# A change to a kernel

A Trainium2 kernel in raw Bass. Each change is traced through the code before it is run; then its result is given, and at the end why.

## The inputs

From the reference program:

~~~python
kernel_name = 'mk_gps_d2_gnn_r8_f0ffe3'
~~~

The reference program's inputs, by name, type and shape:

~~~text
x: float32 [3125, 512]
src: int32 [53125]
dst: int32 [53125]
edge_attr_32: float32 [53125, 32]
edge_attr_4: float32 [53125, 4]
L0_gnn_Wk: float32 [512, 512]
L0_gnn_bk: float32 [512]
L0_gnn_Wq: float32 [512, 512]
L0_gnn_bq: float32 [512]
L0_gnn_Wv: float32 [512, 512]
L0_gnn_bv: float32 [512]
L0_gnn_Wff: float32 [512, 512]
L0_gnn_bff: float32 [512]
L0_mix_qkv_w: float32 [1536, 512]
L0_mix_qkv_b: float32 [1536]
L0_mix_out_w: float32 [512, 512]
L0_mix_out_b: float32 [512]
L0_mix_ln_gamma: float32 [512]
L0_mix_ln_beta: float32 [512]
L0_ffn_Wg: float32 [512, 8]
L0_ffn_bg: float32 [8]
L0_ffn_W1: float32 [8, 512, 256]
L0_ffn_b1: float32 [8, 256]
L0_ffn_W2: float32 [8, 256, 512]
L0_ffn_b2: float32 [8, 512]
L1_gnn_W_pre0: float32 [128, 128]
L1_gnn_b_pre0: float32 [128]
L1_gnn_W_pre1: float32 [128, 128]
L1_gnn_W_nd0: float32 [128, 128]
L1_gnn_b_nd0: float32 [128]
L1_gnn_W_nd1: float32 [128, 128]
L1_gnn_W_g1: float32 [256, 256]
L1_gnn_b_g1: float32 [256]
L1_gnn_W_g2: float32 [256, 256]
L1_gnn_b_g2: float32 [256]
L1_gnn_W_f1: float32 [32, 32]
L1_gnn_W_f2: float32 [32, 512]
L1_gnn_W_s1: float32 [384, 32]
L1_gnn_W_s2: float32 [32, 512]
L1_gnn_W_o0: float32 [128, 128]
L1_gnn_b_o0: float32 [128]
L1_gnn_W_o1: float32 [128, 128]
L1_mix_W_qkv: float32 [1536, 512]
L1_mix_W_proj: float32 [512, 512]
L1_mix_b_proj: float32 [512]
L1_ffn_Wg: float32 [512, 16]
L1_ffn_bg: float32 [16]
L1_ffn_We: float32 [16, 512, 512]
L1_ffn_be: float32 [16, 512]
~~~

## The kernel

This version passes the check below. Parts that the changes do not touch are left out, as marked.

~~~python
from contextlib import ExitStack
import concourse.bass as bass
from concourse import mybir
F32 = mybir.dt.float32
I32 = mybir.dt.int32
BF16 = mybir.dt.bfloat16
F16 = mybir.dt.float16
ALU = mybir.AluOpType
ACT = mybir.ActivationFunctionType
AX = mybir.AxisListType.X
RMAX = bass.bass_isa.ReduceOp.max
P = 128
N = 3125
D = 512
NT = -(-N // P)
NP = NT * P
E = 53125
EU = 16
ET = -(-E // (P * EU)) * EU
# ... lines 20 to 31 left out
XO = -(-XS // 4) * 4
HID = 32
STATS = 7
ST = (ET * P + NT * (P - 1)) // P
SB = 20
SN = ST // SB
SQ = SB // 4
SS = SB // 2
EP = -(-ST // EU)
# ... lines 41 to 48 left out
def need(eng, sem, value):
    if isinstance(value, int) and value <= 0:
        return
    eng.wait_ge(sem, value)
# ... lines 53 to 60 left out
class Stage:
# ... lines 62 to 71 left out
    def sb(self, name, shape, dt=F32):
        return self.ctx.enter_context(self.nc.sbuf_tensor(f"{self.name}_{name}", shape, dt))
    def ps(self, name, shape, dt=F32):
        return self.ctx.enter_context(self.nc.psum_tensor(f"{self.name}_{name}", shape, dt))
# ... lines 76 to 90 left out
def norm_factors(vec, s_step, at, keep, tmp, eps=1e-5):
# ... lines 92 to 102 left out
def put_chunk(pool, io, keep, rec, s_rec, s_put, first, i, count):
    def load(j):
        need(pool, s_put[j % 3], 16 * PUT * (j // 3))
        cols = slice(PUT * (first + j), PUT * (first + j + 1))
# ... lines 107 to 112 left out
    for k in range(PUT):
        col = PUT * (first + i) + k
        pool.indirect_dma_start(
            io["slots1"], bass.IndirectOffsetOnAxis(ap=keep.row1[:, col:col + 1], axis=0), rec[:, i % 3, k, :], None,
# ... lines 117 to 120 left out
def load_consts(nc, io, keep):
    with Stage(nc, "consts") as s:
        tmp = s.sb("tmp", [P, 2, NT])
        s_c, s_st, s_v, s_r = (s.sem(n) for n in ("consts", "stats", "steps", "powers"))
        s_x = [s.sem(f"x{b}") for b in range(NB)]
        with nc.Block() as block:
# ... lines 127 to 130 left out
                xv = io["x"].rearrange("(t p) f -> p t f", p=P)
                for b in range(NB):
                    sp.dma_start(keep.X[:, U * b:U * (b + 1), :], xv[:, U * b:U * (b + 1), :]).then_inc(s_x[b], 16)
                sp.wait_ge(s_c, 32)
            @block.vector
            def _(vec):
                for n in range(NT):
                    vec.wait_ge(s_x[n // U], 16)
                    ins = vec.bn_stats(keep.stats[:, n, :], keep.X[:, n, :])
                ins.then_inc(s_st, 1)
                vec.wait_ge(s_st, 1)
                at = norm_factors(vec, s_v, 0, keep, tmp)
                vec.wait_ge(s_v, at)
                vec.tensor_scalar(tmp[:, 1, :], keep.rstd[:], 1e-5, None, ALU.subtract).then_inc(s_v, 1)
                vec.wait_ge(s_r, 1)
                vec.reciprocal(keep.rstd[:], keep.rstd[:]).then_inc(s_v, 1)
                vec.wait_ge(s_v, at + 2)
                vec.tensor_tensor(tmp[:, 1, :], tmp[:, 1, :], keep.rstd[:], ALU.mult).then_inc(s_v, 1)
                vec.wait_ge(s_v, at + 3)
                vec.tensor_tensor(tmp[:, 1, :], tmp[:, 1, :], keep.rstd[:], ALU.mult).then_inc(s_v, 1)
# ... lines 151 to 160 left out
def sort_keys(vec, s_k, s_key, s_cnt, sort):
# ... lines 162 to 202 left out
        at = 14 + 3 * c
# ... lines 204 to 210 left out
    def rows():
        at = 14 + 3 * SORT_C
        vec.wait_ge(s_k, at)
        vec.tensor_copy(sort.hi[:], sort.pos[:]).then_inc(s_k, 1)
        vec.wait_ge(s_k, at + 1)
        vec.tensor_scalar(sort.lane[:], sort.hi[:], P - 1, None, ALU.bitwise_and).then_inc(s_k, 1)
        vec.tensor_scalar(sort.hi[:], sort.hi[:], -P, None, ALU.bitwise_and).then_inc(s_k, 1)
        vec.wait_ge(s_k, at + 3)
        vec.tensor_scalar(sort.pos[:], sort.lane[:], float(ST), None, ALU.mult).then_inc(s_k, 1)
        vec.wait_ge(s_k, at + 4)
        vec.scalar_tensor_tensor(sort.row[:], sort.hi[:], 1.0 / P, sort.pos[:], ALU.mult, ALU.add).then_inc(s_k, 1)
    def owners():
        at = 14 + 3 * SORT_C + 5
        vec.wait_ge(s_k, at)
        vec.tensor_scalar(sort.start[:], sort.start[:], 1.0 / P, None, ALU.mult).then_inc(s_k, 1)
        vec.wait_ge(s_k, at + 1)
        span = [1, ST, NT]
        vec.tensor_tensor(sort.reached[0:1], sort.tiles[0:1].unsqueeze(2).broadcast_to(span),
                          sort.start[0:1].unsqueeze(1).broadcast_to(span), ALU.is_ge).then_inc(s_k, 1)
        vec.wait_ge(s_k, at + 2)
        vec.tensor_reduce(sort.owner[0:1], sort.reached[0:1], AX, ALU.add).then_inc(s_k, 1)
        vec.wait_ge(s_k, at + 3)
        vec.tensor_scalar(sort.owner_of[0:1], sort.owner[0:1], -1.0, None, ALU.add).then_inc(s_k, 1)
    return member, rank, totals, bases, place, rows, owners
def front0(nc, io, keep):
    with Stage(nc, "f0") as s:
# ... lines 237 to 243 left out
        rows, xin = s.sb("rows", [P, 3, D]), s.sb("xin", [P, 2, D])
        y, e, v = s.sb("y", [P, 2, D]), s.sb("e", [P, 2, D]), s.sb("v", [P, D])
        loc_l = s.sb("loc_l", [ST // 4, 4, P], BF16)
# ... lines 247 to 252 left out
        sort.loads, sort.owner_of = 48, keep.owner
# ... lines 254 to 256 left out
        sort1.member, sort1.rank, sort1.work, sort1.tiles, sort1.owner, sort1.reached = (
            sort.member, sort.rank, sort.work, sort.tiles, sort.owner, sort.reached)
# ... lines 259 to 262 left out
        acc = [s.ps(f"acc{k}", [P, D]) for k in range(3)]
        pkv, pks, pcnt = s.ps("pkv", [P, D]), s.ps("pks", [P, D]), s.ps("pcnt", [P, D])
        s_w, s_wm = [s.sem(f"weights{k}") for k in range(3)], [s.sem(f"mixer_weights{k}") for k in range(3)]
# ... lines 266 to 274 left out
        s_slot, s_loc, s_turn, s_line_out, s_q_in, s_loc_l = (s.sem(n) for n in (
# ... lines 276 to 281 left out
        with nc.Block() as block:
            @block.sync
            def _(sp):
# ... lines 285 to 298 left out
                def tables(i):
                    for j in range(U):
# ... lines 301 to 303 left out
                        for w in range(3):
                            sp.wait_ge(s_rows, 3 * n + w + 1)
                            sp.dma_start(io["att_rows"][w][bass.ds(n * P, P), :], rows[:, w, :]).then_inc(s_store[w], 16)
                passes(sp, NB, tables)
                for w in range(3):
                    sp.wait_ge(s_mm, 3 * (NT - 1) + w + 1)
                    sp.dma_start(W[:, :, D * w:D * (w + 1)],
                                 io["w_mix0"][:, D * w:D * (w + 1)].rearrange("(c p) n -> p c n", p=P)).then_inc(s_wm[w], 16)
# ... lines 312 to 321 left out
                def queries(i):
                    rows = io["att_rows"][0].rearrange("(t p) f -> p t f", p=P)[:, U * i:U * (i + 1), :]
                    sp.dma_start(keep.Q[:, U * i:U * (i + 1), :], rows).then_inc(s_q_in, 16)
# ... lines 325 to 342 left out
            def _(pool):
# ... lines 344 to 347 left out
                def body(b):
                    for h in range(2):
                        need(pool, s_put[h], 16 * EH * b)
                        pool.tensor_copy(row_now[:, h, :], sort.row[:, bass.ds(EU * b + EH * h, EH)])
                        pool.tensor_copy(rec_now[:, h, :, :], sort.rec[:, bass.ds(EU * b + EH * h, EH), :]).then_inc(s_now, 1)
# ... lines 353 to 360 left out
            def _(vec):
# ... lines 362 to 366 left out
                def norms(n):
                    need(vec, s_tp, 2 * n)
                    need(vec, s_res, n)
                    vec.tensor_scalar(xn[:], keep.X[:, n, :], keep.mean[:, bass.ds(n, 1)],
                                      keep.rstd[:, bass.ds(n, 1)], ALU.subtract, ALU.mult).then_inc(s_xn, 1)
                    vec.wait_ge(s_xn, n + 1)
                    vec.tensor_scalar(xh[:], xn[:], keep.rstd2[:, bass.ds(n, 1)], None, ALU.mult).then_inc(s_xh, 1)
                    vec.tensor_tensor(keep.X[:, n, :], keep.X[:, n, :], xn[:], ALU.add).then_inc(s_res, 1)
                def order(n, steps):
                    member, rank, totals, bases, place, placed, owners = steps
# ... lines 377 to 393 left out
                def tables(i):
                    for j in range(U):
# ... lines 396 to 404 left out
                        for w in range(3):
                            vec.wait_ge(s_mm, 3 * n + w + 1)
                            need(vec, s_store[w], 16 * n)
                            vec.tensor_tensor(rows[:, w, :], acc[w][:], bias[:, w, :], ALU.add).then_inc(s_rows, 1)
# ... lines 409 to 411 left out
                def mix_sums(b):
# ... lines 413 to 419 left out
                    vec.tensor_tensor(y[:, 1, :], acc[1][:], bkv[:, 0, :], ALU.add).then_inc(s_y, 1)
                def mix_values(b):
                    vec.wait_ge(s_mix, 3 * b + 3)
                    vec.tensor_tensor(v[:], acc[2][:], bkv[:, 1, :], ALU.add).then_inc(s_v, 1)
# ... lines 424 to 446 left out
                vec.tensor_copy(keep.loc[:], keep.slot[:, :, 1]).then_inc(s_loc, 1)
                vec.wait_ge(s_loc, 1)
            @block.scalar
            def _(act):
                act.wait_ge(s_gb, 32)
                def tables(i):
                    for j in range(U):
# ... lines 454 to 456 left out
                        act.activation(xnT[:, (0, 1, 0, 1, 2)[j], :], tpn[:], ACT.Copy).then_inc(s_xT, 1)
# ... lines 458 to 480 left out
                act.activation(loc_l[:], tph[0:ST // 4, :].rearrange("c (k p) -> c k p", k=4), ACT.Copy).then_inc(s_loc_l, 1)
            @block.tensor
            def _(pe):
# ... lines 484 to 527 left out
                def queries(b, k, i):
                    pe.wait_ge(s_x[k], 16 * (i + 1))
                    if isinstance(b, int) and b == 0:
                        pe.wait_ge(s_wm[0], 16)
# ... lines 532 to 537 left out
                def row_product(b, k, w, s_read, count):
                    need(pe, s_read, count)
                    if isinstance(b, int) and b == 0:
                        pe.wait_ge(s_wm[w], 16)
# ... lines 542 to 569 left out
                pe.wait_ge(s_loc, 1)
# ... lines 571 to 573 left out
def owned(nc, engine, keep, b):
    regs = []
    for j in range(SQ):
        _, four = nc.values_load_multi_w_load_instructions(
            keep.owner[0:1, bass.ds(SB * b + 4 * j, 4)], engines=[engine], min_val=0, max_val=NT - 1,
            skip_runtime_bounds_check_because="each owner counts the starts of 25 blocks that a tile has reached, less one, and the first starts at 0")
        regs.extend(four)
    return regs
def scores0(nc, io, keep):
    with Stage(nc, "s0") as s:
# ... lines 584 to 586 left out
        away, same = s.sb("away", [P, 2, D]), s.sb("same", [P, SQ, D])
# ... lines 588 to 595 left out
        s_bc, s_away, s_same, s_mm, s_prod, s_att = (s.sem(n) for n in (
            "destinations", "distances", "same", "expanded", "edge_products", "scores"))
        with nc.Block() as block:
            @block.sync
            def _(sp):
                sp.dma_start(neg[:], io["neg"][:, :]).then_inc(s_neg, 16)
                lines = io["loc_l"].rearrange("(q a) p -> q (a p)", a=4)
                def body(b):
                    for j in range(SQ):
                        need(sp, s_bc, SQ * (b - 1) + j + 1)
                        sp.dma_start(line[:, j, :], lines[bass.ds(SQ * b + j, 1), :]).then_inc(s_line[j], 16)
# ... lines 607 to 622 left out
            def _(vec):
                vec.memset(ones1[:], 1.0).then_inc(s_const, 1)
                def product(b, k):
# ... lines 626 to 628 left out
                    vec.tensor_tensor(krow[:, k % SS, :], pq[k % 5][:], krow[:, k % SS, :], ALU.mult).then_inc(s_prod, 1)
# ... lines 630 to 665 left out
            def _(pe):
# ... lines 667 to 681 left out
                def body(b):
                    node = owned(nc, mybir.EngineType.PE, keep, b)
# ... lines 684 to 715 left out
def messages0(nc, io, keep):
    with Stage(nc, "m0") as s:
# ... lines 718 to 720 left out
        away, same = s.sb("away", [P, 2, 4, P]), s.sb("same", [P, SQ, 4, P])
        pm = [s.ps(f"pm{k}", [P, 2 * D]) for k in range(4)]
# ... lines 723 to 726 left out
        s_away, s_same, s_msg, s_mm, s_add = (s.sem(n) for n in ("distances", "same", "messages", "products", "added"))
        with nc.Block() as block:
# ... lines 729 to 746 left out
            def _(vec):
                vec.memset(keep.acc[:], 0.0).then_inc(s_clear, 1)
                vec.wait_ge(s_clear, 1)
                def message(b, k):
                    t = SB * b + k
                    vec.wait_ge(s_g[k % SS], 16 * (2 * b + k // SS + 1))
                    rows = by_head(vrow[:, k % SS, :])
                    weights = keep.att[:, bass.ds(t, 1), :].rearrange("p t h -> p (t h)")
                    vec.tensor_tensor(rows, rows, over_head(weights), ALU.mult).then_inc(s_msg, 1)
                def add(t, k, node):
                    vec.wait_ge(s_mm, t + 1)
                    need(vec, s_add, t)
                    vec.tensor_tensor(keep.acc[:, node, :], keep.acc[:, node, :], pm[k % 4][:, 0:ACCW], ALU.add).then_inc(s_add, 1)
                message(0, 0)
                message(0, 1)
                def body(b):
                    node = owned(nc, mybir.EngineType.DVE, keep, b)
# ... lines 764 to 817 left out
def merge0(nc, io, keep):
    with Stage(nc, "g0") as s:
# ... lines 820 to 827 left out
        s_st, s_sm, s_agg, s_o, s_po, s_ta, s_to, s_aT, s_oT, s_mm, s_x = (s.sem(n) for n in (
# ... lines 829 to 876 left out
                def add(i, j):
                    n = U * i + j
                    vec.wait_ge(s_mm, n + 1)
                    vec.wait_ge(s_res, n + 1)
                    vec.tensor_tensor(keep.X[:, n, :], keep.X[:, n, :], pout[j % 2][:], ALU.add).then_inc(s_x, 1)
                    vec.wait_ge(s_x, n + 1)
                    vec.bn_stats(keep.stats[:, n, :], keep.X[:, n, :])
# ... lines 884 to 963 left out
def gates0(nc, io, keep):
    with Stage(nc, "r0") as s:
        RING, HOT = 2 * U, 4
# ... lines 967 to 981 left out
        padded, rows = s.sb("padded", [P, NX0], I32), s.sb("rows", [P, 2, NT], I32)
        pos, row, tile = (s.sb(n, [P, 2, NT]) for n in ("pos", "row", "tile"))
        reached, owner = s.sb("reached", [1, XO, NX0]), s.sb("owner", [1, XO])
# ... lines 985 to 994 left out
        s_row = [s.sem(f"row_out{k}") for k in range(RING)]
        s_rec, s_put = ([s.sem(f"{n}{r}") for r in range(3)] for n in ("records_in", "records_put"))
        with nc.Block() as block:
# ... lines 998 to 1130 left out
            def _(act):
                act.wait_ge(s_w, 48)
                for i in range(NB):
                    for j in range(U):
                        act.wait_ge(s_tp, U * i + j + 1)
                        need(act, s_l, 2 * (i - 1))
                        act.activation(xT[:, i % 2, :, P * j:P * (j + 1)], tp[j][:].rearrange("p (c n) -> p c n", c=KC),
                                       ACT.Copy).then_inc(s_xT, 1)
# ... lines 1139 to 1177 left out
def expert_regs(nc, engine, keep, n):
    _, four = nc.values_load_multi_w_load_instructions(
        keep.expert_of[0:1, n:n + 4], engines=[engine], min_val=0, max_val=NX0 - 1,
        skip_runtime_bounds_check_because="each owner counts the starts of 8 experts that a tile has reached, less one, and the first starts at 0")
    return four
def experts0(nc, io, keep):
    with Stage(nc, "e0") as s:
# ... lines 1185 to 1189 left out
        tp, py = ([s.ps(f"{n}{k}", [P, D]) for k in range(2)] for n in ("tp", "py"))
        ph, tg = ([s.ps(f"{n}{k}", [P, D]) for k in range(2)] for n in ("ph", "tg"))
        s_x, s_out, s_back = ([s.sem(f"{n}{k}") for k in range(r)] for n, r in (("gathered", RX), ("row_out", RY), ("row_back", RG)))
        s_tp, s_xT, s_h, s_pre, s_hid, s_tg, s_hT, s_mm, s_y, s_a0, s_a1 = (s.sem(n) for n in (
            "transposed", "xT", "hidden", "biased", "gelus", "gelusT", "hT", "products", "rows", "first_added", "second_added"))
        with nc.Block() as block:
# ... lines 1196 to 1219 left out
            def _(vec):
                expert = []
                def first(n):
                    if n % 4 == 0:
                        expert.extend(expert_regs(nc, mybir.EngineType.DVE, keep, n))
                    vec.wait_ge(s_h, n + 1)
# ... lines 1226 to 1236 left out
                def add(n, k):
                    q = 2 * n + k
                    vec.wait_ge(s_back[q % RG], 16 * (q // RG + 1))
                    if k == 1:
                        vec.wait_ge(s_a0, n + 1)
                    vec.scalar_tensor_tensor(keep.X[:, n, :], back[:, q % RG, :], keep.gates[:, k, n:n + 1], keep.X[:, n, :],
                                             ALU.mult, ALU.add).then_inc(s_a1 if k else s_a0, 1)
# ... lines 1244 to 1252 left out
            def _(act):
                def turned(n):
                    act.wait_ge(s_tp, n + 1)
                    need(act, s_h, n - 1)
                    act.activation(xT[:, n % 2, :], tp[n % 2][:], ACT.Copy).then_inc(s_xT, 1)
                def gelu(n):
                    act.wait_ge(s_pre, n + 1)
                    need(act, s_tg, n - 1)
                    act.activation(hid[:, n % 2, :], pre[:, n % 2, :], ACT.Gelu_apprx_tanh).then_inc(s_hid, 1)
                def hiddenT(n):
                    act.wait_ge(s_tg, n + 1)
                    need(act, s_mm, n - 1)
                    act.activation(hT[:, n % 2, :], tg[n % 2][:, 0:QF], ACT.Copy).then_inc(s_hT, 1)
# ... lines 1266 to 1274 left out
            def _(pe):
# ... lines 1276 to 1283 left out
                def hidden(n):
# ... lines 1285 to 1291 left out
                    ins.then_inc(s_h, 1)
                def turn_hidden(n):
                    pe.wait_ge(s_hid, n + 1)
# ... lines 1295 to 1316 left out
def tables1(nc, io, keep):
    with Stage(nc, "t1") as s:
# ... lines 1319 to 1335 left out
        s_sq, s_n1, s_g1, s_g1T, s_g2, s_g2T, s_x1, s_nd, s_row = (s.sem(n) for n in (
# ... lines 1337 to 1341 left out
        with nc.Block() as block:
            @block.sync
            def _(sp):
# ... lines 1345 to 1351 left out
                def body(i):
# ... lines 1353 to 1356 left out
                    sp.dma_start(by_d[:, bass.ds(U * i, U), :], drow[:]).then_inc(s_rout, 16)
                    sp.wait_ge(s_prow, U * (i + 1))
                    sp.wait_ge(s_row, U * (i + 1))
                    sp.dma_start(by_s[:, bass.ds(U * i, U), :], srow[:]).then_inc(s_rout, 16)
# ... lines 1361 to 1372 left out
            def _(vec):
                def body(i):
                    for j in range(U):
# ... lines 1376 to 1378 left out
                        vec.tensor_scalar(xn[:, j, :], keep.X[:, n, :], keep.mean[:, bass.ds(n, 1)],
                                          keep.rstd[:, bass.ds(n, 1)], ALU.subtract, ALU.mult).then_inc(s_xn, 1)
# ... lines 1381 to 1397 left out
                    for j in range(U):
                        vec.wait_ge(s_nd, U * i + j + 1)
                        vec.tensor_tensor(srow[:, j, 3 * P:4 * P], pr[j % 2][:, 0:P], b_nd0[:], ALU.add)
                        vec.tensor_copy(srow[:, j, 4 * P:SW], pr[j % 2][:, P:D]).then_inc(s_row, 1)
                passes(vec, NB, body)
            @block.scalar
            def _(act):
# ... lines 1405 to 1409 left out
                def body(i):
                    need(act, s_xout, 16 * U * i)
                    need(act, s_x1, i)
                    for j in range(U):
                        n = U * i + j
                        act.wait_ge(s_tp, n + 1)
                        act.activation(xT[:, :, P * j:P * (j + 1)], tp[j % 2][:].rearrange("p (c n) -> p c n", c=KC),
                                       ACT.Copy).then_inc(s_xT, 1)
# ... lines 1418 to 1423 left out
                    for j in range(U):
                        act.wait_ge(s_pr, U * i + j + 1)
                        act.activation(drow[:, j, :], pr[j % 2][:, 0:DW], ACT.Copy).then_inc(s_drow, 1)
# ... lines 1427 to 1438 left out
            def _(pe):
                def body(i):
# ... lines 1441 to 1479 left out
                    for j in range(U):
                        n = U * i + j
                        if j >= 2:
                            pe.wait_ge(s_row, n - 1)
# ... lines 1484 to 1489 left out
def mixer1(nc, io, keep):
    with Stage(nc, "x1") as s:
        BANKS = 5
# ... lines 1493 to 1497 left out
        acc = [s.ps(f"acc{k}", [P, D]) for k in range(BANKS)]
# ... lines 1499 to 1503 left out
        s_mm, s_q, s_k, s_v, s_kv, s_end = (s.sem(n) for n in ("products", "queries", "keys", "values", "kv", "blocks"))
        rec = s.sb("rec", [P, 3, PUT, RW])
        s_rec, s_put = ([s.sem(f"{n}{r}") for r in range(3)] for n in ("records_in", "records_put"))
        with nc.Block() as block:
# ... lines 1508 to 1533 left out
            def _(vec):
                vec.memset(ones[:], 1.0).then_inc(s_const, 1)
                vec.memset(zeros[:], 0.0).then_inc(s_const, 1)
                def body(i):
                    for j in range(U):
# ... lines 1539 to 1542 left out
                        vec.tensor_scalar(q[:, j, :], acc[3 * j % BANKS][:], 0.0, DH ** -0.5, ALU.max, ALU.add).then_inc(s_q, 1)
                        vec.wait_ge(s_mm, 3 * n + 2)
                        need(vec, s_kv, n - U + 1)
                        ins = vec.tensor_scalar(k_[:, j, :], acc[(3 * j + 1) % BANKS][:], 0.0, DH ** -0.5, ALU.max, ALU.add)
# ... lines 1547 to 1555 left out
                vec.memset(keep.acc[:], 0.0)
# ... lines 1557 to 1564 left out
            def _(act):
# ... lines 1566 to 1568 left out
                def body(i):
                    for j in range(U):
# ... lines 1571 to 1573 left out
                        act.activation(v[:, j, :], acc[(3 * j + 2) % BANKS][:], ACT.Copy).then_inc(s_v, 1)
# ... lines 1575 to 1580 left out
            def _(pe):
# ... lines 1582 to 1584 left out
                def products(i, j):
                    n = U * i + j
                    pe.wait_ge(s_x[j], 16 * (i + 1))
                    for w in range(3):
# ... lines 1589 to 1593 left out
                        for f in range(KC):
                            for c in range(KC) if w == 0 or f == 0 else ():
                                if w == 0:
                                    ins = pe.matmul(acc[b][:, P * f:P * (f + 1)], W[:, c, P * f:P * (f + 1)],
                                                    xT[:, j, P * c:P * (c + 1)], start=c == 0, stop=c == KC - 1)
                                else:
                                    ins = pe.matmul(acc[b][:], xT[:, j, P * c:P * (c + 1)], W[:, c, D * w:D * (w + 1)],
# ... lines 1601 to 1613 left out
                def body(i):
                    for j in range(U):
                        n = U * i + j
                        products(i, j)
                        if not (isinstance(n, int) and n == 0):
                            sums(i, (j - 1) % U, n - 1)
                passes(pe, NB, body)
# ... lines 1621 to 1629 stand in the diff
        rec = s.sb("rec", [P, EU // B, B, RW])
        tag, loc = s.sb("tag", [P, 2, B], I32), s.sb("loc", [P, 2, B])
        srow, drow = s.sb("srow", [P, S, SW]), s.sb("drow", [P, SD, DW])
        ipT, attrT = s.sb("ipT", [P, BW]), s.sb("attrT", [HID, BW])
        soft, hid = s.sb("soft", [2 * HID, BW]), s.sb("hid", [2 * HID, 2, BW])
# ... lines 1635 to 1651 stand in the diff
            if isinstance(b, int) and not 0 <= EU * b + k < ST:
                return None
            return b + k // EU, k % EU
        def steps(b):
            return range(ST - EU * b) if isinstance(b, int) and b == EP - 1 else range(EU)
        def bodies(eng, body):
            body(0)
            with eng.Fori(1, EP - 2) as b:
                body(b)
            body(EP - 2)
            body(EP - 1)
        with nc.Block() as block:
            @block.sync
            def _(sp):
                sp.dma_start(numbers[:], io["numbers"][:, :]).then_inc(s_num, 16)
                records = io["slots1"].rearrange("(p t) k -> p t k", p=P)
                def body(b):
                    for k in steps(b):
                        if k % B == 0:
                            need(sp, s_msg, EU * (b - 1) + k + B)
                            sp.dma_start(rec[:, k // B], records[:, bass.ds(EU * b + k, B), :]).then_inc(s_rec[k // B], 16)
                bodies(sp, body)
            @block.gpsimd
            def _(pool):
                def gather(b, k):
                    t = EU * b + k
                    if k % B == 0:
                        pool.wait_ge(s_rec[k // B], 16 * (b + 1))
                    need(pool, s_msg, t - S + 1)
                    need(pool, s_h, 4 * b + k // B - 1)
                    pool.sem_inc(s_go, 1)
                    for n, row, table in ((1, drow[:, k % SD, :], io["drow"]), (0, srow[:, k % S, :], io["srow"])):
                        pool.indirect_dma_start(
# ... lines 1685 to 1713 stand in the diff
                vec.tensor_scalar(w_c[:], w_c[:], 1.0 / 3.0, None, ALU.mult).then_inc(s_pre, 1)
                w_dot = w_2[HID:2 * HID, 0:P]
                vec.tensor_scalar(w_dot, w_dot, 3.0 ** -0.5, None, ALU.mult).then_inc(s_pre, 1)
                vec.wait_ge(s_pre, 2)
                vec.wait_ge(s_num, 16)
                st = Steps(vec, s_st, DV)
                def pair(b, k):
                    vec.wait_ge(s_g[k], 32 * (b + 1))
                    vectors = drow[:, k % SD, 0:3 * P]
                    vec.tensor_tensor(vectors, vectors, srow[:, k % S, 0:3 * P], ALU.mult).then_inc(s_prod, 1)
                def hidden(b, k):
                    q = 4 * b + k // B
                    vec.wait_ge(s_soft, 3 * (q + 1))
                    need(vec, s_wm, B * (q - 1))
                    vec.scalar_tensor_tensor(hid[:, k // B % 2, :], ph[:], 0.0, soft[:], ALU.max, ALU.add).then_inc(s_hid, 1)
                def equals(b, k):
# ... lines 1730 to 1732 left out
                    need(vec, s_same, q - 1)
                    vec.tensor_scalar(tag[:, par, :], rec[:, k // B, :, 2].bitcast(I32), FAR + P - 1, None, ALU.bitwise_and).then_inc(s_loc, 1)
                    vec.wait_ge(s_loc, 2 * q + 1)
                    vec.tensor_copy(loc[:, par, :], tag[:, par, :]).then_inc(s_loc, 1)
                    vec.wait_ge(s_loc, 2 * q + 2)
                    need(vec, s_seg, B * (q - 1))
                    vec.tensor_tensor(same[:, par], numbers[:].unsqueeze(1).broadcast_to([P, B, P]),
                                      loc[:, par, :].unsqueeze(2).broadcast_to([P, B, P]), ALU.is_equal).then_inc(s_same, 1)
                def message(b, k):
                    t, par = EU * b + k, k % 2
                    st.begin(t)
                    ws, msgs, x = w[:, par, :], msg[:, par, :], xs[:, par, :]
                    x0 = srow[:, k % S, 3 * P:4 * P]
                    def three(x):
                        return x.rearrange("p (c u) -> p c u", c=3)
                    vec.wait_ge(s_xs, t + 1)
                    st.did(vec.tensor_tensor(x[:, 0:P], xd[:, par, 0:P], xd[:, par, P:2 * P], ALU.add))
                    vec.wait_ge(s_wf, t + 1)
                    vec.tensor_tensor(ws, pws[par][:], ws, ALU.mult).then_inc(s_w2, 1)
                    st.wait()
                    st.did(vec.tensor_tensor(x[:, 0:P], x[:, 0:P], xd[:, par, 2 * P:3 * P], ALU.add))
                    vec.wait_ge(s_w2, t + 1)
                    need(vec, s_seg, t - 1)
                    st.did(vec.tensor_tensor(x0w[:, par, :], x0, ws[:, 3 * P:D], ALU.mult))
                    st.did(vec.tensor_tensor(three(msgs[:, 2 * P:P + D]), three(x[:, 2 * P:P + D]),
                                             ws[:, 2 * P:3 * P].unsqueeze(1).broadcast_to([P, 3, P]), ALU.mult))
                    vec.wait_ge(s_st, DV * t + 2)
                    st.did(vec.tensor_tensor(msgs[:, 0:2 * P], x[:, 0:2 * P], ws[:, 0:2 * P], ALU.mult))
                    vec.wait_ge(s_st, DV * t + 4)
                    for c in range(3):
                        m = msgs[:, P * (c + 2):P * (c + 3)]
# ... lines 1764 to 1769 stand in the diff
                for k in range(B, PAIR):
                    pair(0, k)
                hidden(0, 0)
                def body(b):
                    for k in steps(b):
                        if there := at(b, k + PAIR):
# ... lines 1776 to 1785 stand in the diff
                act.dma_start(w_f1[:], io["w_f1"][:, :]).then_inc(s_w, 16)
                for c, part in enumerate((3, 0, 2, 1)):
                    cols, of = slice(P * c, P * (c + 1)), slice(P * part, P * (part + 1))
                    act.dma_start(w_2[0:HID, cols], io["w_s2"][:, of]).then_inc(s_w, 16)
                    act.dma_start(w_2[HID:2 * HID, cols], io["w_f2"][:, of]).then_inc(s_w, 16)
                act.preload_act_table_set("natural_log_exp_and_others")
                act.wait_ge(s_w, 160)
                def scaled(b, k):
                    t, par = EU * b + k, k % 2
                    act.wait_ge(s_g[k], 32 * (b + 1))
                    need(act, s_msg, t - 1)
                    act.sem_inc(s_go2, 1)
                    act.activation(xs[:, par, P:P + D], srow[:, k % S, 3 * P:SW], ACT.Copy, scale=rec[:, k // B, k % B, 3:4])
                    for c in range(3):
                        ins = act.activation(xd[:, par, P * c:P * (c + 1)], srow[:, k % S, P * (4 + c):P * (5 + c)], ACT.Copy,
                                             scale=rec[:, k // B, k % B, 4 + c:5 + c])
                    ins.then_inc(s_xs, 1)
                def factor(b, k):
                    t, par = EU * b + k, k % 2
                    act.wait_ge(s_wm, t + 1)
                    act.activation(w[:, par, :], pwf[par][:], ACT.Copy).then_inc(s_wf, 1)
                def turn(b, k):
                    q = 4 * b + k // B
                    act.wait_ge(s_at, q + 1)
                    need(act, s_h, q)
                    act.activation(attrT[:], pat[:], ACT.Copy).then_inc(s_atT, 1)
                    act.wait_ge(s_ip, B * (q + 1))
                    act.activation(ipT[:], pip[:], ACT.Copy).then_inc(s_ipT, 1)
                def soften(b, k):
                    q = 4 * b + k // B
                    act.wait_ge(s_h, q + 1)
                    need(act, s_hid, q)
                    act.activation(soft[:], ph[:], ACT.Abs).then_inc(s_soft, 1)
                    act.wait_ge(s_soft, 3 * q + 1)
# ... lines 1820 to 1838 stand in the diff
                            soften(*there)
                        if there := at(b, k + 1):
# ... lines 1841 to 1848 stand in the diff
                def inner(b, k):
                    t = EU * b + k
                    pe.wait_ge(s_prod, t + 1)
                    if k % B == 0:
                        need(pe, s_ipT, 4 * b + k // B)
                    for c in range(3):
                        ins = pe.matmul(pip[:, P * (k % B):P * (k % B + 1)], drow[:, k % SD, P * c:P * (c + 1)], keep.ident[:],
                                        start=c == 0, stop=c == 2)
                    ins.then_inc(s_ip, 1)
                def attributes(b, k):
                    q = 4 * b + k // B
                    pe.wait_ge(s_rec[k // B], 16 * (b + 1))
                    need(pe, s_atT, q)
                    for n in range(B):
                        ins = pe.transpose(pat[:, P * n:P * (n + 1)], rec[:, k // B, n, RW - HID:RW], keep.ident[:])
                    ins.then_inc(s_at, 1)
                def hidden(b, k):
                    q = 4 * b + k // B
                    pe.wait_ge(s_atT, q + 1)
                    pe.wait_ge(s_ipT, q + 1)
                    need(pe, s_hid, q)
# ... lines 1870 to 1874 left out
                    ins.then_inc(s_h, 1)
                def weights(b, k):
                    t, par, cols = EU * b + k, k // B % 2, slice(P * (k % B), P * (k % B + 1))
                    pe.wait_ge(s_hid, 4 * b + k // B + 1)
                    need(pe, s_w2, t - 1)
                    pe.matmul(pws[k % 2][:], hid[0:HID, par, cols], w_2[0:HID, :], start=True, stop=True)
                    pe.matmul(pwf[k % 2][:], hid[HID:2 * HID, par, cols], w_2[HID:2 * HID, :], start=True, stop=True).then_inc(s_wm, 1)
                def sums(b, k):
                    t = EU * b + k
# ... lines 1884 to 1890 stand in the diff
                    inner(0, k)
                attributes(0, 0)
                hidden(0, 0)
                for k in range(B, PAIR - 1):
                    inner(0, k)
                weights(0, 0)
                def body(b):
                    for k in steps(b):
                        if there := at(b, k + 1):
                            weights(*there)
                        if there := at(b, k - 1):
                            sums(*there)
                        if there := at(b, k + PAIR - 1):
                            inner(*there)
                        if k % B == 0 and (there := at(b, k + B)):
                            attributes(*there)
                        if k % B == 1 and (there := at(b, k + 3)):
                            hidden(*there)
                bodies(pe, body)
                sums(*at(EP - 1, ST - EU * (EP - 1) - 1))
def merge1(nc, io, keep):
    with Stage(nc, "g1") as s:
# ... lines 1913 to 1919 left out
        s_st, s_x0, s_agg, s_o, s_po, s_ta, s_to, s_aT, s_oT, s_mm, s_x = (s.sem(n) for n in (
            "steps", "x_scalars", "edges", "mixed", "attended", "edgesT", "mixedT", "aT", "oT", "products", "x"))
        with nc.Block() as block:
            @block.sync
            def _(sp):
                def body(i):
                    for j in range(U):
# ... lines 1927 to 1930 left out
                        rows = bass.ds(n * P, P)
                        sp.dma_start(own[:, j, :], io["srow"][rows, 3 * P:SW]).then_inc(s_in[j], 16)
                        sp.dma_start(q[:, j, :], io["qT"][n]).then_inc(s_in[j], 16)
                        sp.dma_start(xin[:, j, :], io["x_kept"][rows, :]).then_inc(s_in[j], 16)
                passes(sp, NB, body)
            @block.vector
            def _(vec):
                st = Steps(vec, s_st, 2)
                def sum_edges(i, j):
                    n = U * i + j
                    vec.wait_ge(s_in[j], 48 * (i + 1))
                    vec.tensor_tensor(own[:, j, :], keep.acc[:, n, :], own[:, j, :], ALU.add).then_inc(s_agg, 1)
# ... lines 1943 to 1952 left out
                def add(i, j):
                    n = U * i + j
                    vec.wait_ge(s_mm, n + 1)
                    x = keep.X[:, n, :]
                    vec.tensor_tensor(x[:, 0:P], xin[:, j, 0:P], pout[j % 2][:, 0:P], ALU.add).then_inc(s_x0, 1)
                    vectors = x[:, P:D].rearrange("p (u c) -> p c u", c=3)
                    before = xin[:, j, P:D].rearrange("p (u c) -> p c u", c=3)
                    vec.tensor_tensor(vectors, before, pout[j % 2][:, P:D].rearrange("p (c u) -> p c u", c=3),
                                      ALU.add).then_inc(s_x, 1)
                    vec.wait_ge(s_x, n + 1)
                    vec.wait_ge(s_x0, n + 1)
                    vec.bn_stats(keep.stats[:, n, :], x)
# ... lines 1965 to 1977 left out
            def _(act):
# ... lines 1979 to 1981 left out
                def body(i):
                    for j in range(U):
# ... lines 1984 to 1986 left out
                        act.activation(aT[:, j, :], tpa[:], ACT.Copy).then_inc(s_aT, 1)
                        act.wait_ge(s_to, n + 1)
                        act.activation(oT[:, j, :], tpo[:], ACT.Copy).then_inc(s_oT, 1)
# ... lines 1990 to 2032 left out
def route1(nc, io, keep):
    with Stage(nc, "r1") as s:
# ... lines 2035 to 2040 left out
        s_w, s_f, s_xn, s_tp, s_xT, s_sum, s_mean, s_l, s_st, s_e = (s.sem(n) for n in (
            "weights", "valid_factors", "normed", "transposed", "xT", "sums", "mean", "logits", "steps", "exps"))
        s_out = [s.sem(f"xT_out{j}") for j in range(U)]
        with nc.Block() as block:
# ... lines 2045 to 2057 left out
            def _(act):
                def body(i):
                    for j in range(U):
# ... lines 2061 to 2064 left out
                        act.activation(xT[:, j, :], tp[j % 2][:], ACT.Copy).then_inc(s_xT, 1)
                passes(act, NB, body)
                act.wait_ge(s_st, 4)
                act.activation(l[:], l[:], ACT.Exp).then_inc(s_e, 1)
            @block.vector
            def _(vec):
                vec.tensor_tensor(keep.rstd[:], keep.rstd[:], keep.valid[:], ALU.mult).then_inc(s_f, 1)
                vec.wait_ge(s_f, 1)
                def body(i):
                    for j in range(U):
                        n = U * i + j
                        need(vec, s_tp, n - U + 1)
                        vec.tensor_scalar(xn[:, j, :], keep.X[:, n, :], keep.mean[:, bass.ds(n, 1)],
                                          keep.rstd[:, bass.ds(n, 1)], ALU.subtract, ALU.mult).then_inc(s_xn, 1)
# ... lines 2079 to 2130 left out
def linear1(nc, io, keep):
    with Stage(nc, "l1") as s:
# ... lines 2133 to 2135 left out
        s_w, s_mm, s_y, s_o = s.sem("weights"), s.sem("products"), s.sem("biased"), s.sem("rows")
        s_x = [s.sem(f"xT_in{j}") for j in range(U)]
        s_out = [s.sem(f"out{j}") for j in range(U)]
        with nc.Block() as block:
            @block.sync
            def _(sp):
                e = sp.value_load(keep.expert[0:1, 0:1], min_val=0, max_val=NX1 - 1)
                sp.dma_start(W[:], io["we"][bass.ds(e, 1)].rearrange("a (c p) n -> p (a c) n", p=P)).then_inc(s_w, 16)
                sp.dma_start(be[:], io["be"][bass.ds(e, 1)].rearrange("a n -> (a n)").partition_broadcast(P)).then_inc(s_w, 16)
# ... lines 2145 to 2177 left out
            def _(act):
                def body(i):
                    for j in range(U):
                        n = U * i + j
                        act.wait_ge(s_o, n + 1)
                        rows = N - P * (NT - 1) if last_tile(n) else P
                        act.dma_start(io["out"][bass.ds(P * n, rows), :], out[0:rows, j, :]).then_inc(s_out[j], 16)
# ... lines 2185 to 2189 left out
def program(nc, io, stop=99):
    with Stage(nc, "keep") as s:
        keep = Kept()
        keep.X = s.sb("x", [P, NT, D])
        keep.ident = s.sb("ident", [P, P])
        keep.stats = s.sb("stats", [P, NT, 6])
        keep.mean, keep.rstd, keep.rstd2 = (s.sb(n, [P, NT]) for n in ("mean", "rstd", "rstd2"))
        keep.valid = s.sb("valid", [P, NT])
        keep.row1, keep.owner1 = s.sb("row1", [P, ET], I32), s.sb("owner1", [1, ST + 4], I32)
# ... lines 2199 to 2204 left out
        with Stage(nc, "keep0") as s0:
# ... lines 2206 to 2208 left out
            with ExitStack() as early:
                keep.sort.rec = early.enter_context(nc.sbuf_tensor("sort_rec", [P, ET, 2], I32))
                keep.sort.key, keep.sort.idx, keep.sort.hi, keep.sort.lane = (
                    early.enter_context(nc.sbuf_tensor(f"sort_{n}", [P, ET], I32)) for n in ("key", "idx", "hi", "lane"))
                keep.sort.group, keep.sort.pos = (early.enter_context(nc.sbuf_tensor(f"sort_{n}", [P, ET], F32)) for n in ("group", "pos"))
            keep.att = s0.sb("att", [P, ST, H])
            with Stage(nc, "queries") as s1:
                with ExitStack() as early:
                    keep.sort.member, keep.sort.rank = (early.enter_context(nc.sbuf_tensor(f"sort_{n}", [P, NT, ET], F16)) for n in ("member", "rank"))
                    keep.sort.work = early.enter_context(nc.sbuf_tensor("sort_work", [P, NT, SORT_W], F32))
                    keep.sort.tiles, keep.sort.owner = (early.enter_context(nc.sbuf_tensor(f"sort_{n}", [1, ST], F32)) for n in ("tiles", "owner"))
                with ExitStack() as early:
                    keep.sort.reached = early.enter_context(nc.sbuf_tensor("sort_reached", [1, ST, NT], F16))
# ... lines 2222 to 2226 left out
                keep.acc = s2.sb("acc", [P, NT, ACCW])
# ... lines 2228 to 2359 left out
~~~

## The check

Each version is built for the chip and then run in the instruction-level simulator with its race detector on. The run must end, and the outputs must be finite and agree with the reference within bounds. A version can fail by a data race, a semaphore race, a deadlock, NaN or inf, wrong values, a read of memory that it has not written, or a refusal by the build. The simulator fills memory that was never written with NaN and refuses most reads of bytes that still belong to an earlier tile. The race detector takes semaphore waits and drains, with what follows from them, as order. Queue order serves between TensorE's matmuls and transposes, except in the row-tile case below; on another engine it does not order a compute instruction's write after an earlier compute instruction's read, whatever the distance. It also counts as data races, when nothing orders them, two engines on one PSUM bank and 32-partition quadrant, reads included; two matmuls from different row tiles of one tiling mode into one bank and quadrant; and two Pool instructions in which different Q7 cores both read or both write the same 16 partitions, the cores being counted from each operand's start partition. A wait on an engine's compute instruction covers its earlier compute instructions. Most reads of SBUF or PSUM bytes last written under another tensor's name are refused, padding included.

## Change 1, to the kernel above

~~~diff
--- before.py
+++ after.py
@@ -1621,9 +1621,9 @@
                 sums(NB - 1, U - 1, NT - 1)
 def edges1(nc, io, keep):
     with Stage(nc, "m1") as s:
-        S, R, B = EU, 4, 4
+        S, B = EU, 4
         SD = EH
-        GATHER, PAIR, LAG = 10, 8, 4
+        GATHER, PAIR = 10, 8
         BW = B * P
         w_c, w_f1, w_2 = s.sb("w_c", [P, HID]), s.sb("w_f1", [HID, HID]), s.sb("w_2", [2 * HID, D])
         numbers = s.sb("numbers", [P, P])
@@ -1635,17 +1635,17 @@
         w = s.sb("w", [P, 2, D])
         xs, xd = s.sb("xs", [P, 2, P + D]), s.sb("xd", [P, 2, 3 * P])
         x0w = s.sb("x0w", [P, 2, P])
-        msg, same, out = s.sb("msg", [P, 2, P + D]), s.sb("same", [P, 2, B, P]), s.sb("out", [P, R, D])
+        msg, same = s.sb("msg", [P, 2, P + D]), s.sb("same", [P, 2, B, P])
         pip, ph, pm, pat = s.ps("pip", [P, D]), s.ps("ph", [2 * HID, D]), s.ps("pm", [P, D]), s.ps("pat", [HID, D])
         pws, pwf = ([s.ps(f"{n}{k}", [P, D]) for k in range(2)] for n in ("pws", "pwf"))
         s_w, s_pre, s_num = s.sem("weights"), s.sem("prepared"), s.sem("node_numbers")
         s_rec = [s.sem(f"records{j}") for j in range(EU // B)]
         s_g = [s.sem(f"gathered{k}") for k in range(S)]
         s_go = s.sem("go")
-        s_prod, s_ip, s_ipT, s_at, s_atT, s_h, s_soft, s_hid, s_wm, s_wf, s_w2, s_xs, s_st, s_loc, s_same, s_msg, s_seg, s_row, s_add = (
+        s_prod, s_ip, s_ipT, s_at, s_atT, s_h, s_soft, s_hid, s_wm, s_wf, s_w2, s_xs, s_st, s_loc, s_same, s_msg, s_seg, s_add = (
             s.sem(n) for n in ("pair_products", "inner", "innerT", "attributes", "attributesT", "hidden_sums", "soft_steps", "hidden",
                                "weight_products", "factors", "edge_weights", "scaled", "steps", "locals", "same", "messages", "sums",
-                               "rows", "added"))
+                               "added"))
         s_go2 = s.sem("go_scalar")
         DV = 5
         def at(b, k):
@@ -1685,29 +1685,13 @@
                             row, None, table,
                             bass.IndirectOffsetOnAxis(ap=rec[:, k // B, k % B, n:n + 1].bitcast(I32), axis=0),
                         ).then_inc(s_g[k % S], 16)
-                def add(t, k, node):
-                    pool.wait_ge(s_row, t + 1)
-                    need(pool, s_add, t)
-                    pool.tensor_tensor(keep.acc[:, node, :], keep.acc[:, node, :], out[:, k % R, :], ALU.add).then_inc(s_add, 1)
-                def owners(b, k):
-                    _, four = nc.values_load_multi_w_load_instructions(
-                        keep.owner1[0:1, bass.ds(EU * b + k, LAG)], engines=[mybir.EngineType.Pool], min_val=0, max_val=NT - 1,
-                        skip_runtime_bounds_check_because="each owner counts the starts of 25 blocks that a tile has reached, less one, and the first starts at 0")
-                    return four
                 def body(b):
                     for k in steps(b):
                         if there := at(b, k + GATHER):
                             gather(*there)
-                        if at(b, k - LAG):
-                            if k % LAG == 0:
-                                node = owners(b, k)
-                            add(EU * b + k - LAG, k, node[k % LAG])
                 for k in range(GATHER):
                     gather(0, k)
                 bodies(pool, body)
-                node = owners(0, ST)
-                for k in range(LAG):
-                    add(ST - LAG + k, k, node[k])
             @block.vector
             def _(vec):
                 vec.wait_ge(s_w, 16 * 10)
@@ -1764,6 +1748,15 @@
                         ins = vec.scalar_tensor_tensor(m, x0w[:, par, :], rec[:, k // B, k % B, 4 + c:5 + c], m, ALU.mult, ALU.add)
                     ins.then_inc(s_msg, 1)
                     st.end()
+                def add(t, node):
+                    vec.wait_ge(s_seg, t + 1)
+                    need(vec, s_add, t)
+                    vec.tensor_tensor(keep.acc[:, node, :], keep.acc[:, node, :], pm[:], ALU.add).then_inc(s_add, 1)
+                def owners(b, k):
+                    _, four = nc.values_load_multi_w_load_instructions(
+                        keep.owner1[0:1, bass.ds(EU * b + k + 2, B)], engines=[mybir.EngineType.DVE], min_val=0, max_val=NT - 1,
+                        skip_runtime_bounds_check_because="each owner counts the starts of 25 blocks that a tile has reached, less one, and the first starts at 0")
+                    return four
                 for k in range(B):
                     pair(0, k)
                 equals(0, 0)
@@ -1776,10 +1769,17 @@
                             pair(*there)
                         if k % B == 1 and (there := at(b, k + 3)):
                             equals(*there)
+                        if k % B == 0:
+                            node = owners(b, k)
                         message(b, k)
+                        if at(b, k - 2):
+                            add(EU * b + k - 2, node[k % B])
                         if k % B == 2 and (there := at(b, k + 2)):
                             hidden(*there)
                 bodies(vec, body)
+                node = owners(0, ST - 2)
+                for k in range(2):
+                    add(ST - 2 + k, node[2 + k])
             @block.scalar
             def _(act):
                 act.dma_start(w_c[:], io["w_s1"][2 * P:3 * P, :]).then_inc(s_w, 16)
@@ -1820,19 +1820,12 @@
                     act.activation(soft[:], soft[:], ACT.Exp, scale=-1.0).then_inc(s_soft, 1)
                     act.wait_ge(s_soft, 3 * q + 2)
                     act.activation(soft[:], soft[:], ACT.Ln, scale=0.5, bias=0.5).then_inc(s_soft, 1)
-                def rows(b, k):
-                    t = EU * b + k
-                    act.wait_ge(s_seg, t + 1)
-                    need(act, s_add, t - R + 1)
-                    act.activation(out[:, k % R, :], pm[:], ACT.Copy).then_inc(s_row, 1)
                 turn(0, 0)
                 soften(0, 0)
                 scaled(0, 0)
                 factor(0, 0)
                 def body(b):
                     for k in steps(b):
-                        if there := at(b, k - 2):
-                            rows(*there)
                         if k % B == 1 and (there := at(b, k + 3)):
                             turn(*there)
                         if k % B == 2 and (there := at(b, k + 2)):
@@ -1841,8 +1834,6 @@
                             scaled(*there)
                             factor(*there)
                 bodies(act, body)
-                rows(*at(EP - 1, ST - EU * (EP - 1) - 2))
-                rows(*at(EP - 1, ST - EU * (EP - 1) - 1))
             @block.tensor
             def _(pe):
                 pe.wait_ge(s_pre, 2)
@@ -1884,7 +1875,7 @@
                     mine = same[:, k // B % 2, k % B, :]
                     pe.wait_ge(s_same, 4 * b + k // B + 1)
                     pe.wait_ge(s_msg, t + 1)
-                    need(pe, s_row, t)
+                    need(pe, s_add, t)
                     pe.matmul(pm[:], mine, msg[:, k % 2, P:P + D], start=True, stop=False)
                     pe.matmul(pm[:, 0:P], mine, msg[:, k % 2, 0:P], start=False, stop=True).then_inc(s_seg, 1)
                 for k in range(B):
~~~

### Trace

1. Hunks in order.
 - Constants: `R` and `LAG` go; `S`, `B`, `GATHER`, `PAIR` stay.
 - Tensors and semaphores: SBUF tensor `out` ([P, 4, 512] fp32) and semaphore `s_row` go.
 - Pool: `add` and `owners` go, so Pool only gathers.
 - Vector: new `add` (reads PSUM `pm`, updates `keep.acc`, increments `s_add`) and new `owners` (reads `keep.owner1` from `EU * b + k + 2`).
 - Vector body: a load at `k % B == 0`, an `add` at lag 2, and two tail adds.
 - Scalar: `rows` goes, in the body and the tail.
 - Tensor: `sums` waits on `s_add >= t` instead of `s_row >= t`.

2. Constants. ET = 26 * 16 = 416 and NT = 25. ST = (53248 + 3175) // 128 = 440, and EP = 28. The last body, b = 27, has steps 432 to 439, so k runs 0 to 7.

3. Is the owner index right? The old code at step t used `owner1[t]` for block t - 4, so block u has its owner at `owner1[u + 4]`. The new code loads from t0 + 2 at a step t0 divisible by 4. `add(EU * b + k - 2, node[k % B])` therefore takes `owner1[t + 2]` for block t - 2, which is u + 4.
 - First trip: the load covers [2..5]. k = 2 adds block 0 with [4], and k = 3 adds block 1 with [5].
 - Middle, b = 5, k = 4, t = 84: the load covers [86..89], and block 82 takes [86].
 - Tail: `owners(0, ST - 2)` loads [440..443]. `node[2]` is [442] for block 438 and `node[3]` is [443] for block 439. The tensor has ST + 4 = 444 entries, so this is in bounds. All 440 blocks are added once.

4. Who writes the loaded bytes? The old code guarded the load with `if at(b, k - LAG)`, so entries 0 to 3 were never read. The new load at b = 0, k = 0 also reads entries 2 and 3. The printed writer, `sort.owner_of[0:1]`, is filled from `sort.owner` of length ST. The line that binds it for `sort1`, and any clearing of the four leading entries, is left out. The two registers concerned, `node[0]` and `node[1]` of the first load, are used by nothing: `at(0, -2)` and `at(0, -1)` return None. A garbage value cannot become an address, and the range check at run time is skipped. The bytes belong to a tensor that stays open through the program, so no other tensor's name is on them. Whether they are initialised stays open.

5. `pm` between TensorE and Vector. `sums(t)` waits `need(pe, s_add, t)`, that is, all adds through block t - 1. `add(t)` waits `s_seg >= t + 1`, and the increment sits on the second matmul. By the Trainium skill's PSUM page, two engines must not be in one bank and quadrant at once. Write t, read t and write t + 1 are chained by these two waits, and Scalar no longer touches `pm`. The eight PSUM tensors are `pip`, `ph`, `pm`, `pat`, two `pws` and two `pwf`, one bank each.

6. `keep.acc` between successive adds. Two consecutive blocks often share a node, making a read after write on Vector, which the skill's Vector page says needs a semaphore. `need(vec, s_add, t)` supplies it, since add t - 1 raises `s_add` to t. The clearing of `acc` is in an earlier stage, and Pool no longer writes it.

7. Operand legality. `tensor_tensor` takes one SBUF and one PSUM input and writes SBUF, all [P, 512] fp32 from partition 0. `messages0` has the same form on Vector with register-held `node`. The skill allows one PSUM tensor input per Vector instruction, and this has one.

8. Can the cycle Vector to TensorE and back lock? Vector step t does `message(t)` and then `add(t - 2)`, which needs `sums(t - 2)`. TensorE runs that in its step t - 1, after `weights(t)`.
 - `sums(t - 2)` needs `s_msg >= t - 1` and `s_add >= t - 2`, both met by Vector step t - 1.
 - `message(t)` needs `weights(t)` (TensorE step t - 1), `factor(t)` (Scalar step t - 1) and `s_seg >= t - 1`. None needs Vector step t.
 - At t = 2, `add(0)` precedes `hidden` for group 1. `sums(0)` is in TensorE step 1 and needs only message 0. `weights(4)` in step 3 then gets its `s_hid >= 2`.
 - At the end, `add(437)` in step 439 gives `s_add` = 438, which `sums(438)` needs. `add(438)` gives 439, which the tail `sums(439)` needs. `add(439)` then waits `s_seg >= 440`. The chain ends.

9. Waits removed from Scalar: `s_seg >= t + 1` and the one on `s_add`. Did they protect other writes?
 - `scaled(t)` rewrites `xs` and `xd` after `need(act, s_msg, t - 1)`, so message t - 2 has finished.
 - `factor(t)` rewrites `w[par]` behind that same wait on its queue.
 - `attrT` and `ipT` sit behind `need(act, s_h, q)`, and `soft` behind `need(act, s_hid, q)`.
 None leaned on `rows`.

10. Waits removed from Pool: `s_row` and `s_add`. Pool can now run further ahead.
 - `srow` slot t overwrites block t - 16. `need(pool, s_msg, t - S + 1)` covers message t - 16, which itself waited on `s_xs`, so both readers are done.
 - `drow` slot t overwrites block t - 8. `need(pool, s_h, 4 * b + k // B - 1)` means the hidden product of group q - 2 is done. That product waited on `s_ipT`, which waited on `s_ip` for the whole group, and so covers `inner` and `pair`.
 - `s_g[k]` gets its next 32 only after message t - 16, whose chain includes the waits of `pair` and `scaled` on the previous 32. No semaphore race appears.
 - Pool's reads of `rec` finish before `s_g`, hence before the message that lets SP reload `rec`.

11. Vector's own buffers. `msg` is rewritten after `need(vec, s_seg, t - 1)`, which also implies message t - 2 completed, covering `x0w`. `same` waits `s_seg >= B * (q - 1)`. The inserted add increments only `s_add` and leaves the five `st.did` counts per message unchanged. Dropping `out` frees 8 KiB per partition.

12. Weighing. Ordering, indices, operand rules and progress close on printed lines. The riskiest new access is the first load of `owner1[2:4]`. No printed line writes those entries, and only the unused registers keep garbage from mattering. If the entries are unwritten and the register load is checked for that, the run would stop there with G. The riskiest access for ordering is the Vector read of `pm`, closed by `need(pe, s_add, t)`. The forecast is a pass, with that first load as the main reservation.

Verdict before the run: it passes the check (chance of passing: 62 in 100).

### Result

The version read memory that it had not written, or went out of bounds.

~~~text
RuntimeError: Attempt to read data for sbuf tensor keep_owner1 (id: 14) accessed memory that's partially uninitialized
~~~

## Trying a fix

Step 4, taken up in step 12, found it: the "partially uninitialized" read of `keep_owner1` fits Vector's first `owners(0, 0)`, which spans [2..5]. Entries 2 and 3 are likely unwritten. Rotating a load of [4..7] supplies blocks 0 and 1 without widening what is read.

~~~diff
--- before.py
+++ after.py
@@ -1771,5 +1771,9 @@
                             equals(*there)
                         if k % B == 0:
-                            node = owners(b, k)
+                            if at(b, k - 2):
+                                node = owners(b, k)
+                            else:
+                                four = owners(0, 2)
+                                node = four[2:] + four[:2]
                         message(b, k)
                         if at(b, k - 2):
~~~

`at(0, -2)` is None, so only the first group loads [4..7], the same range the old Pool code read first. After rotation `node[2]` is [4] and `node[3]` is [5]; later loads start at 6 and end at 443. The count of loads and registers is unchanged. The remaining risk is a fault that the early stop hid, such as an ordering or value error further into the stage. Chance of passing: 87 in 100.

The patched version passed the check.

The run confirms that the first group's load alone set off the refusal, and that no second fault showed behind it; the patched version was not run on a chip. The patch cures the fault: entries 2 and 3 are no longer read, with no added wait and nothing of the change given up. The tries call those entries "likely unwritten", which rests on left-out lines; the message and the pass bear it out.

## Why change 1 failed

The deciding rule is the check's: a register load of memory never written fails, whether or not the value is used. Before the change the guard `if at(b, k - LAG)` kept the first load from running before k = 4, and the tail `owners(0, ST)` began at entry 440, so no load reached below entry 4.

On a chip the stale words would go into two registers that no address uses, with the runtime bounds check skipped, so by the code only the checker objects (not run).

The trace in hindsight. Step 4 found the exact place: "The new load at b = 0, k = 0 also reads entries 2 and 3". It then let the fact that `node[0]` and `node[1]` go unused weigh against a failure. The check refuses the read itself, whatever becomes of the value. Step 12 made the stop conditional on the load being checked, although the stated check already names a read of memory that the version has not written.

The printed lines pointed further. `ST + 4` together with the old guard and the load at `EU * b + k` shows a layout with four leading entries that the passing version of this stage never read, and no printed line fills them. The line that binds the owner output for `sort1` is left out, so a clearing there could not be wholly excluded, but unwritten was the likelier reading.

The recounts of step 3 hold: block 438 takes `[442]`, block 439 takes `[443]`. The patched version passed with every wait of the change as it was, which agrees with the ordering steps in the simulator.

To carry over. When a multi-value register load is shifted or loses its guard, list every entry that its first trip reads and find each one's writer. An entry whose register is never used still counts as a read of unwritten memory in this check.
